# A change to a kernel

A Trainium2 kernel in raw Bass. Each change is traced through the code before it is run; then its result is given, and at the end why.

## The inputs

The reference program's inputs, by name, type and shape:

~~~text
x: float32 [3125, 48]
src: int32 [100000]
dst: int32 [100000]
edge_attr_40: float32 [100000, 40]
edge_type_8: int32 [100000]
edge_weight: float32 [100000]
edge_weight1: float32 [100000, 1]
node_type_119: int32 [3125]
node_vec: float32 [3125]
L0_gnn_Wq: float32 [4, 48, 48]
L0_gnn_gq: float32 [4, 48]
L0_gnn_bq: float32 [4, 48]
L0_gnn_Wk: float32 [4, 48, 48]
L0_gnn_gk: float32 [4, 48]
L0_gnn_bk: float32 [4, 48]
L0_gnn_Wm: float32 [4, 48, 48]
L0_gnn_Wu: float32 [4, 96, 48]
L0_gnn_go: float32 [4, 48]
L0_gnn_bo: float32 [4, 48]
L0_gnn_F1W: float32 [40, 48]
L0_gnn_F1b: float32 [48]
L0_gnn_F2W: float32 [48, 48]
L0_gnn_F2b: float32 [48]
L0_gnn_gn: float32 [48]
L0_gnn_bn: float32 [48]
L0_gnn_emb: float32 [119, 32]
L0_gnn_adapt: float32 [32, 32]
L3_gnn_weight1: float32 [8, 48, 48]
L3_gnn_weight2: float32 [8, 48, 48]
L3_gnn_bias1: float32 [48]
L3_gnn_bias2: float32 [48]
~~~

## The kernel

This version passes the check below. Parts that the changes do not touch are left out, as marked.

~~~python
import math
from contextlib import ExitStack
import numpy as np
import concourse.bass as bass
import concourse.mybir as mybir
F32 = mybir.dt.float32
BF16 = mybir.dt.bfloat16
F16 = mybir.dt.float16
I32 = mybir.dt.int32
ALU = mybir.AluOpType
ACT = mybir.ActivationFunctionType
X = mybir.AxisListType.X
P = 128
# ... lines 14 to 16 left out
RBF = 40
GD = 32
# ... lines 19 to 23 left out
ET = E // EP
PAIRS = NB * NB
G = 4
T = -(-(E // P + PAIRS + (G - 1) * NB) // (4 * G)) * (4 * G)
NG = T // G
PAD = 48
CW, W, NORM, SL, DL, GIDX = 50, 51, 52, 53, 54, 55
GATES = 56
RW = GATES + H
META = GATES - CW
# ... lines 34 to 40 stand in the diff
FIRST = 2048
SW = H + 1
SPB = 10
# ... lines 44 to 49 stand in the diff
        self.engine, self.sem, self.base, self.n = engine, sem, base, 0
    def note(self, instruction):
        self.n += 1
# ... lines 53 to 56 left out
def sort_edges(nc, mem, io):
    KT = 20
    RT = 8
# ... lines 60 to 62 left out
    RSLOTS = 4
# ... lines 64 to 66 left out
    with ExitStack() as ctx:
        def sb(name, shape, dt):
            return ctx.enter_context(nc.sbuf_tensor(name, shape, dt))
# ... lines 70 to 75 left out
        key = sb("key", [EP, ET], F16)
# ... lines 77 to 82 left out
        def sb(name, shape, dt):
            return inner.enter_context(nc.sbuf_tensor(name, shape, dt))
# ... lines 85 to 91 left out
        turn = sb("turn", [EP, ET], F32)
# ... lines 93 to 102 left out
        before = sb("before", [NB, 1], F32)
# ... lines 104 to 114 left out
        s_in = sem("s_in")
# ... lines 116 to 138 left out
        with nc.Block() as block:
            @block.sync
            def _(sp):
                for tile, name in ((src_i, "src"), (dst_i, "dst"), (typ_i, "edge_type_8")):
                    sp.dma_start(tile[:], io[name].rearrange("(p t) -> p t", p=EP)).then_inc(s_in, 16)
                sp.dma_start(wt[:], io["edge_weight"].rearrange("(p t) -> p t", p=EP)).then_inc(s_in, 16)
                sp.dma_start(nrm[:], io["edge_weight1"].rearrange("(p t) o -> p (t o)", p=EP)).then_inc(s_in, 16)
# ... lines 146 to 171 left out
            def _(act):
                act.wait_ge(s_turn, 1)
                nc.scalar.activation(sine, turn[:], ACT.Sin, scale=SIN_SCALE).then_inc(s_sine, 1)
# ... lines 175 to 220 left out
            def _(dve):
                dve.wait_ge(s_in, 80)
# ... lines 223 to 241 left out
                v.tensor_scalar(turn[:], turn[:], -1.0, 1.0, ALU.max, ALU.min).then_inc(s_turn, 1)
# ... lines 243 to 319 left out
        def sb(name, shape, dt):
            return ctx.enter_context(nc.sbuf_tensor(name, shape, dt))
        rec = sb("rec", [EP, RSLOTS, RT, RW], F32)
# ... lines 323 to 328 left out
        part = sb("part", [EP, RT, 2, NB], F32)
# ... lines 330 to 347 left out
        s_turned = sem("s_turned")
# ... lines 349 to 361 left out
        turned = [ps(f"turned{b}", [NB, RT, P], BF16) for b in range(2)]
# ... lines 363 to 367 left out
        with nc.Block() as block:
# ... lines 369 to 423 left out
            def _(pe):
                def lists(n, slot, first):
# ... lines 426 to 428 left out
                        nc.tensor.transpose(turned[b][:, j, 0:EP], ohb[:, b, j], mem["ident_bf"][0:EP, 0:EP])
# ... lines 430 to 435 left out
                    last.then_inc(s_turned, 1)
                def filters(n, slot, first):
                    pe.wait_ge(s_eat[slot], loaded(n, slot, 16, RSLOTS))
# ... lines 439 to 463 left out
            def _(dve):
# ... lines 465 to 469 left out
                def hots(n, slot, first):
# ... lines 471 to 475 left out
                    v.tensor_copy(keyp[:, b], key[:, cols]).then_inc(s_hot, 1)
                    v.tensor_tensor(ohb[:, b], sblk[:, cols].unsqueeze(2).to_broadcast([EP, RT, NB]), iota,
                                    ALU.is_equal).then_inc(s_hot, 1)
                def ranks(n, slot, first):
# ... lines 480 to 482 left out
                    if not first:
                        dve.wait_ge(s_scat[slot], loaded(n, slot, 16 * RT, RSLOTS) - 16 * RT)
                    v.tensor_copy(rec[:, slot, :, CW:GATES], meta[:, cols]).then_inc(s_meta, 1)
# ... lines 486 to 520 left out
def constants(nc, mem):
    with nc.sbuf_tensor("diff", [P, P], F32) as diff, nc.semaphore("s_diff") as s_diff, \
# ... lines 523 to 531 left out
        def _(dve):
# ... lines 533 to 537 left out
            nc.vector.tensor_scalar(mem["apart"][:], diff[:], 0.0, -BIG, ALU.not_equal, ALU.mult).then_inc(s_made, 1)
            nc.vector.memset(mem["cap"][:], CAP).then_inc(s_made, 1)
            dve.wait_ge(s_made, 7)
def tile_tables(nc, mem):
    for name, shape, dt in (("where", [1, NG * WHERE], I32), ("spot", [1, T2], I32), ("goes_on", [P, NG], F32),
                            ("fresh", [P, NG], F32), ("last", [1, NB], I32)):
        mem[name] = nc.alloc_sbuf_tensor("m_" + name, shape, dt)
    with ExitStack() as ctx:
        def sb(name, shape, dt=F32):
            return ctx.enter_context(nc.sbuf_tensor(name, shape, dt))
# ... lines 548 to 563 left out
        with nc.Block() as block:
# ... lines 565 to 569 left out
            def _(dve):
# ... lines 571 to 583 left out
                ch.step(v.tensor_scalar(mem["last"][:], groups[:], 1.0, None, ALU.subtract))
# ... lines 585 to 600 left out
                ch.note(v.tensor_scalar(sums_at[:], blk2, float(SPB), float(512 - SPB * SW), ALU.is_ge, ALU.mult))
                ch.step(v.tensor_scalar(bank[:], blk2, float(2 * SPB), float(512 - SPB * SW), ALU.is_ge, ALU.mult))
                ch.step(v.tensor_tensor(sums_at[:], sums_at[:], bank[:], ALU.add))
# ... lines 604 to 617 stand in the diff
        s_rec, s_oht, s_out = ([room.sem(f"{name}{b}") for b in range(SLOTS)] for name in ("s_rec", "s_oht", "s_out"))
        s_second = room.sem("s_second")
        s_weighted = room.sem("s_weighted")
        s_hs, s_wide, s_hot, s_ptr, s_sums, s_turned, s_acc, s_init = (
            room.sem(n) for n in ("s_hs", "s_wide", "s_hot", "s_ptr", "s_sums", "s_turned", "s_acc", "s_init"))
        def store(engine, tiles):
            def stage(n, b, first):
                _, at = nc.values_load_multi_w_load_instructions(
                    mem["entry"][0:1, bass.ds(n * G + tiles[0], len(tiles))], engines=[engine.engine], min_val=0,
                    max_val=NB * ROW + SPARE - 1,
                    skip_runtime_bounds_check_because="tile_tables takes them from pairs and spare places")
                for k, j in enumerate(tiles):
                    engine.wait_ge(s_acc, n * G + (j + 1))
                    place = mem["ADJ"][bass.ds(at[k], ROW)].rearrange("(p h d) c -> p h d c", p=P, h=2)
                    engine.dma_start(place[:, :, 0], acc[:, b * G + j].rearrange("p (h c) -> p h c", h=2)
                                     ).then_inc(s_out[b], 16)
            return stage
        with nc.Block() as block:
            @block.gpsimd
            def _(pool):
                nc.gpsimd.dma_start(mem["META"], mem["meta"][:]).then_inc(s_second, 16)
                nc.gpsimd.dma_start(mem["PLACE2"], mem["place2"][:]).then_inc(s_second, 16)
                pool.wait_ge(s_second, 32)
            @block.sync
            def _(sp):
                in_turns(sp, [(store(sp, (0, 1, 2, 3)), 0)], SLOTS)
                for b in range(SLOTS):
                    sp.wait_ge(s_out[b], 16 * G * NG // SLOTS)
            @block.scalar
# ... lines 647 to 673 stand in the diff
            @block.tensor
            def _(pe):
                def turn(n, b, first):
                    pe.wait_ge(s_hot, n + 1)
                    if past(n, 2):
# ... lines 679 to 685 stand in the diff
                    pe.wait_ge(s_weighted, n + 1)
# ... lines 687 to 693 stand in the diff
                in_turns(pe, [(turn, 0), (products, 0)], SLOTS)
            @block.vector
# ... lines 696 to 709 stand in the diff
                    for j in range(G):
                        last = v.tensor_scalar(hd[:, b, j], mem["iota_bf"][:], column(b, j, DL), None, ALU.is_equal)
                    last.then_inc(s_hot, 1)
                def add_up(j):
                    def stage(n, b, first):
                        if j == 0:
                            dve.wait_ge(s_sums, n + 1)
                            if not first:
                                dve.wait_ge(s_out[b], loaded(n, b, 16 * G, SLOTS) - 16 * G)
                        if j > 0 or past(n, 1):
                            dve.wait_ge(s_acc, n * G + j)
                        slot = b * G + j
                        v.scalar_tensor_tensor(acc[:, slot], acc[:, (slot - 1) % (SLOTS * G)],
                                               mem["keep"][:, bass.ds(n * G + j, 1)], sums[b % 2][:, j],
                                               ALU.mult, ALU.add).then_inc(s_acc, 1)
                    return stage
                v.memset(acc[:, SLOTS * G - 1], 0.0).then_inc(s_init, 1)
                dve.wait_ge(s_init, 1)
                in_turns(dve, [(sources, 0), (add_up(0), 2), (destinations, 0), (add_up(1), 2), (add_up(2), 2), (add_up(3), 2)], SLOTS)
def scratch(nc):
    def dram(name, shape, dt=F32):
        return nc.dram_tensor(name, shape, dt, kind="Internal").ap()
    mem = {}
    mem["REC"] = dram("REC", [T * P, RW])
    mem["REC_G"] = mem["REC"].rearrange("(g p r) w -> g p (r w)", p=P, r=G)
    mem["REC2"] = dram("REC2", [T2 * P, META - 2])
# ... lines 736 to 742 stand in the diff
                            ("apart", [P, P], BF16), ("upper", [P, P], F32), ("lower", [P, P], F32),
                            ("iota", [P, P], F32), ("iota_bf", [P, P], BF16), ("cap", [P, G], F32)):
        mem[name] = nc.alloc_sbuf_tensor("m_" + name, shape, dt)
    return mem
# ... lines 747 to 754 stand in the diff
        ctx.callback(self.clear)
    def sb(self, name, shape, dt=F32):
        return self.ctx.enter_context(self.nc.sbuf_tensor(self.prefix + name, shape, dt))
# ... lines 758 to 765 left out
def in_turns(engine, stages, slots=2, count=NG):
    most = max(lag for _, lag in stages)
    def turn(n, slot):
        for stage, lag in stages:
            if isinstance(n, int):
                if 0 <= n - lag < count:
                    stage(n - lag, (n - lag) % slots, n - lag < slots)
            else:
                stage(n - lag, (slot - lag) % slots, False)
    start = -(-(most + slots) // slots)
    for n in range(slots * start):
        turn(n, n % slots)
    with engine.Fori(start, count // slots) as i:
        for b in range(slots):
            turn(slots * i + b, b)
    for n in range(count, count + most):
        turn(n, n % slots)
def laps(engine, stages, slots=12, count=NG):
    most = max(lag for _, lag in stages)
    assert most < slots and count % slots == 0
    def turn(n, slot, lap):
        for stage, lag in stages:
            if isinstance(n, int):
                if 0 <= n - lag < count:
                    stage(n - lag, (n - lag) % slots, (n - lag) // slots)
            else:
                stage(n - lag, (slot - lag) % slots, lap if slot >= lag else lap - 1)
    start = -(-(most + slots) // slots)
    for n in range(slots * start):
        turn(n, n % slots, None)
    with engine.Fori(start, count // slots) as i:
        for b in range(slots):
            turn(slots * i + b, b, i)
    for n in range(count, count + most):
        turn(n, n % slots, None)
def loaded(n, slot, each, slots):
    return each * (n // slots) + each if isinstance(n, int) else (each // slots) * (n - slot) + each
def past(n, count):
    return not isinstance(n, int) or n >= count
# ... lines 805 to 854 left out
def turn_nodes(nc, pe, x, w, banks, s_turned, s_copied, ident):
    for q in range(-(-NB // 4)):
# ... lines 857 to 860 left out
        last.then_inc(s_turned, 1)
def copy_turned(nc, act, xT, w, banks, s_turned, s_copied):
    for q in range(-(-NB // 4)):
        n = min(4, NB - 4 * q) * P
        act.wait_ge(s_turned, q + 1)
        nc.scalar.copy(xT[0:w, 4 * q * P:4 * q * P + n], banks[q % 2][0:w, 0:n]).then_inc(s_copied, 1)
QUADS = -(-NB // 4)
def start_nodes(nc, mem, io, tables):
# ... lines 869 to 872 left out
        mem[name] = nc.alloc_sbuf_tensor("m_" + name, shape, dt)
# ... lines 874 to 878 left out
    with ExitStack() as ctx:
        room = Room(nc, ctx, "i_")
# ... lines 881 to 888 left out
        s_turned, s_copied, s_ej, s_dve, s_clip, s_log = (
            room.sem(n) for n in ("s_turned", "s_copied", "s_ej", "s_dve", "s_clip", "s_log"))
# ... lines 891 to 893 left out
        with nc.Block() as block:
# ... lines 895 to 918 left out
            def _(pool):
# ... lines 920 to 923 left out
                for c in range(NB):
                    nc.gpsimd.indirect_dma_start(
                        out=ei[:, c], out_offset=None, in_=io["L0_gnn_emb"],
                        in_offset=bass.IndirectOffsetOnAxis(ap=z[:, c:c + 1], axis=0)).then_inc(s_ei, 16)
# ... lines 928 to 950 left out
                v.tensor_scalar(clipped[:], mem["mult"][:], 1.0, None, ALU.max).then_inc(s_clip, 1)
                dve.wait_ge(s_x, 32)
                ch.note(v.tensor_tensor(gd[:, :, 0:H], mem["x"][:], per_node(mem["mult"][:], H), ALU.mult))
                ch.note(v.tensor_copy(gd[:, :, 80], mem["mult"][:]))
# ... lines 955 to 968 left out
def first_places(pe, mem, values):
    first = pe.snap(values[0] >> 11)
    at = [v.with_bounds(min_val=0, max_val=(NB - 1) * DW) for v in (first, *values[1:])]
# ... lines 972 to 988 left out
def gather(nc, out, hot, table, at, w):
    for k in range(3):
        last = nc.tensor.matmul(out, hot, table[k][:, bass.ds(at, w)], start=(k == 0), stop=(k == 2))
    return last
def zero_sums(nc, mem, sums):
    for c in range(3):
        last = nc.tensor.matmul(sums[:, c, 0:SPB * SW], mem["nothing"][:], mem["zeros"][:], start=True, stop=False,
                                skip_group_check=True)
# ... lines 997 to 1000 left out
def read_sums(nc, v, ch, mem, sums):
    for c in range(3):
        n = min(SPB, NB - c * SPB)
        ch.step(v.tensor_copy(mem["sums"][:, c * SPB:c * SPB + n], sums[:, c, 0:n * SW].rearrange(
            "p (c w) -> p c w", w=SW)))
def gate_pass(nc, mem):
    SLOTS = 12
# ... lines 1008 to 1015 stand in the diff
        scaled = room.sb("scaled", [P, 2, G])
        gated = room.sb("gated", [P, G, H])
# ... lines 1018 to 1020 left out
        parts = room.sb("parts", [P, SW, NG])
        s_in = [room.sem(f"s_in{b}") for b in range(SLOTS)]
        s_got, s_ej, s_cross, s_shift, s_scaled, s_gated, s_msg, s_rest, s_split, s_agg, s_part, s_dve = (
            room.sem(n) for n in ("s_got", "s_ej", "s_cross", "s_shift", "s_scaled", "s_gated", "s_msg", "s_rest",
                                  "s_split", "s_agg", "s_part", "s_dve"))
        got = [room.ps(f"got{b}", [P, G, 113]) for b in range(KEPT)]
        sums = [room.ps(f"sums{b}", [P, 512]) for b in range(2)]
        def upper(ap):
            return ap.bitcast(BF16).rearrange("p (w h) -> p w h", h=2)[:, :, 1]
        with nc.Block() as block:
            @block.sync
# ... lines 1032 to 1043 stand in the diff
                def embeddings(n, b, lap):
                    act.wait_ge(s_got, n + 1)
                    if past(n, KEPT):
                        act.wait_ge(s_split, n - (KEPT - 1))
                        act.wait_ge(s_agg, n - (KEPT - 1))
                    nc.scalar.copy(msg[:, b % KEPT, :, H], got[b % KEPT][:, :, 80])
                    nc.scalar.copy(ejm[:, b % KEPT], got[b % KEPT][:, :, H:81]).then_inc(s_ej, 1)
                def keep_sums(n, b, lap):
                    act.wait_ge(s_agg, n + 1)
                    nc.scalar.copy(parts[:, :, bass.ds(n, 1)].rearrange("p w o -> p (w o)"),
                                   sums[b % 2][:, 0:SW]).then_inc(s_part, 1)
                laps(act, [(keep_sums, 4), (embeddings, 0)], SLOTS)
            @block.tensor
            def _(pe):
                at = {}
                def offsets(n, b, lap):
                    at[b] = load_places(nc, mem, n)
# ... lines 1061 to 1072 stand in the diff
                    if past(n, 2):
                        pe.wait_ge(s_part, n - 1)
# ... lines 1075 to 1081 stand in the diff
            @block.gpsimd
            def _(pool):
                def less_high(n, b, lap):
                    pool.wait_ge(s_msg, n + 1)
                    if past(n, KEPT):
# ... lines 1087 to 1099 left out
            def _(dve):
                v = nc.vector
                def crossed(n, b, lap):
                    dve.wait_ge(s_ej, n + 1)
                    v.tensor_tensor(cross[:], ejm[:, b % KEPT, :, 0:GD], got[b % KEPT][:, :, 81:113], ALU.mult
                                    ).then_inc(s_cross, 1)
                def shifts(n, b, lap):
                    dve.wait_ge(s_cross, n + 1)
# ... lines 1108 to 1117 stand in the diff
                    v.tensor_tensor(msg[:, b % KEPT, :, 0:H], gated[:], got[b % KEPT][:, :, 0:H], ALU.mult
                                    ).then_inc(s_msg, 1)
                laps(dve, [(crossed, 0), (shifted, 1), (shifts, 0), (times_h, 1), (cut_off, 0)], SLOTS)
                dve.wait_ge(s_part, NG)
# ... lines 1122 to 1125 left out
        room = Room(nc, ctx, "ag_")
# ... lines 1127 to 1137 left out
                ch.step(v.tensor_scalar(total[:], mem["sums"][:, :, H], 1e-8, None, ALU.max))
# ... lines 1139 to 1142 left out
def attention_tables(nc, mem, io, layer):
    with ExitStack() as ctx:
        room = Room(nc, ctx, f"t{layer}_")
# ... lines 1146 to 1152 left out
        s_w, s_dve, s_turned, s_copied, s_qk = (room.sem(n) for n in ("s_w", "s_dve", "s_turned", "s_copied", "s_qk"))
# ... lines 1154 to 1156 left out
        with nc.Block() as block:
# ... lines 1158 to 1178 left out
            def _(dve):
# ... lines 1180 to 1191 left out
                in_thirds(v, ch, mem["table_d"], DW, SW + H, ones[:].unsqueeze(2), rest[:, :, 0:1])
                norm(nc, dve, ch, sc, q[:, :, 0:H], q[:, :, 0:H], rows[:, 0], rows[:, 1])
                norm(nc, dve, ch, sc, kk[:, :, 0:H], kk[:, :, 0:H], rows[:, 2], rows[:, 3])
                in_thirds(v, ch, mem["table_d"], DW, 0, kk[:], rest[:])
                in_thirds(v, ch, mem["table_s"], SW3, 0, q[:], rest[:])
def attention_pass(nc, mem, layer):
    SLOTS = 12
# ... lines 1199 to 1206 stand in the diff
        diff = room.sb("diff", [P, 2, G])
        es = room.sb("es", [P, 2, G])
# ... lines 1209 to 1212 left out
        tops = room.sb("tops", [P, NG], BF16)
        parts = room.sb("parts", [P, SW, NG])
        s_in = [room.sem(f"s_in{b}") for b in range(SLOTS)]
        s_got, s_key, s_prod, s_raw, s_mt, s_top, s_ref, s_less, s_diff, s_es, s_msg = (
            room.sem(n) for n in ("s_got", "s_key", "s_prod", "s_raw", "s_mt", "s_top", "s_ref", "s_less",
# ... lines 1218 to 1221 left out
        gotd = [wide[b][:, 0:2 * G * SW].rearrange("p (g w) -> p g w", w=2 * SW) for b in range(KEPT)]
        refs = [wide[b][:, 2 * G * SW:2 * G * SW + G] for b in range(KEPT)]
        gotq = [room.ps(f"gotq{b}", [P, G, SW]) for b in range(2)]
        mt = room.ps("mt", [P, G, P])
        sums = room.ps("sums", [P, 512])
        def upper(ap):
            return ap.bitcast(BF16).rearrange("p (w h) -> p w h", h=2)[:, :, 1]
        with nc.Block() as block:
            @block.sync
# ... lines 1231 to 1242 stand in the diff
                at = {}
                def offsets(n, b, lap):
                    if b < SLOTS - 1:
                        at[b] = load_places(nc, mem, n)
                def own_offsets(n, b, lap):
                    if b == SLOTS - 1:
                        at[b] = load_places(nc, mem, n)
                def first_addresses(n, b, lap):
                    if not isinstance(n, int):
                        pe.to_reg((n - 3) * 2 + tops_at)
                    at[b] = at[b], first_places(pe, mem, at[b])
# ... lines 1254 to 1280 stand in the diff
                    pe.wait_ge(s_split, n + 1)
                    if past(n, 1):
                        pe.wait_ge(s_part, n)
# ... lines 1284 to 1290 stand in the diff
                          (other_addresses, 1), (first_gathers, 1), (offsets, 0), (last_gathers, 1)], SLOTS)
            @block.scalar
            def _(act):
# ... lines 1294 to 1296 left out
                def messages(n, b, lap):
# ... lines 1298 to 1300 left out
                    for j in range(G):
                        last = nc.scalar.activation(msg[:, b % KEPT, j], gotd[b % KEPT][:, j, SW:2 * SW], ACT.Copy,
                                                    scale=es[:, b % 2, j:j + 1])
                    last.then_inc(s_msg, 1)
                def keep_sums(n, b, lap):
                    act.wait_ge(s_agg, n + 1)
                    nc.scalar.copy(parts[:, :, bass.ds(n, 1)].rearrange("p w o -> p (w o)"),
                                   sums[:, 0:SW]).then_inc(s_part, 1)
                laps(act, [(keep_sums, 6), (exponent, 3), (messages, 3)], SLOTS)
            @block.gpsimd
            def _(pool):
                def less_high(n, b, lap):
                    pool.wait_ge(s_msg, n + 1)
# ... lines 1314 to 1325 left out
                laps(pool, [(less_high, 3), (less_middle, 3)], SLOTS)
            @block.vector
            def _(dve):
# ... lines 1329 to 1335 stand in the diff
                    v.tensor_tensor(prod[:], key[:], gotq[b % 2][:], ALU.mult).then_inc(s_prod, 1)
                def totals(n, b, lap):
                    dve.wait_ge(s_prod, n + 1)
                    v.tensor_reduce(raw[:, b % KEPT], prod[:], X, ALU.add).then_inc(s_raw, 1)
                def top(n, b, lap):
                    dve.wait_ge(s_mt, n + 1)
                    v.tensor_reduce(tops[:, bass.ds(n, 1)], mt[:].rearrange("p j e -> p (j e)"), X, ALU.max
                                    ).then_inc(s_top, 1)
                def differences(n, b, lap):
                    dve.wait_ge(s_ref, n + 1)
                    if past(n, 2):
                        dve.wait_ge(s_es, n - 1)
                    v.tensor_tensor(diff[:, b % 2], raw[:, b % KEPT], refs[b % KEPT], ALU.subtract
                                    ).then_inc(s_less, 1)
                def capped(n, b, lap):
                    dve.wait_ge(s_less, n + 1)
# ... lines 1352 to 1358 stand in the diff
            @block.scalar
            def _(act):
                act.wait_ge(s_scale, 1)
                nc.scalar.activation(scale, scale, ACT.Exp).then_inc(s_exp, 1)
            @block.vector
            def _(dve):
# ... lines 1365 to 1371 left out
                v.tensor_scalar(scale, scale, 20.0, None, ALU.min).then_inc(s_scale, 1)
# ... lines 1373 to 1377 left out
def add_groups(nc, dve, ch, mem, parts, carry):
    v = nc.vector
    last = []
    for w in range(SW):
        ch.note(v.tensor_tensor_scan(parts[:, w], carry, parts[:, w], 0.0, ALU.mult, ALU.add))
        if w % 6 == 2 and len(last) < NB:
            c = len(last)
            _, at = nc.values_load_multi_w_load_instructions(
# ... lines 1386 to 1390 left out
        ch.note(v.tensor_copy(mem["sums"][:, c], parts[:, :, bass.ds(last[c], 1)].rearrange("p w o -> p (w o)")))
    dve.wait_ge(ch.sem, ch.base + ch.n)
def update(nc, mem, io, layer):
    with ExitStack() as ctx:
        room = Room(nc, ctx, f"u{layer}_")
# ... lines 1396 to 1403 left out
        s_w, s_dve, s_turned, s_copied, s_turned2, s_copied2, s_mean, s_m, s_mc, s_z = (
            room.sem(n) for n in ("s_w", "s_dve", "s_turned", "s_copied", "s_turned2", "s_copied2", "s_mean", "s_m",
# ... lines 1406 to 1410 left out
        with nc.Block() as block:
# ... lines 1412 to 1416 left out
            def _(act):
                copy_turned(nc, act, hT, H, banks, s_turned, s_copied)
                copy_turned(nc, act, mT, H, banks, s_turned2, s_copied2)
                for q in range(QUADS):
                    n = min(4, NB - 4 * q) * P
                    act.wait_ge(s_m, q + 1)
                    nc.scalar.copy(aT[:, 4 * q * P:4 * q * P + n], mbank[q % 2][:, 0:n]).then_inc(s_mc, 1)
# ... lines 1424 to 1445 left out
            def _(dve):
                v = nc.vector
                ch = Chain(dve, s_dve)
                ch.step(v.tensor_scalar(den[:], mem["sums"][:, :, H], 1e-10, None, ALU.add))
                ch.step(v.reciprocal(den[:], den[:]))
                v.tensor_tensor(mean[:], mem["sums"][:, :, 0:H], per_node(den[:], H), ALU.mult).then_inc(s_mean, 1)
# ... lines 1452 to 1462 left out
        room = Room(nc, ctx, f"r{k}_")
# ... lines 1464 to 1474 left out
def propagate(nc, mem, half, steps, degrees, chunks):
    SLOTS = 3
# ... lines 1477 to 1479 left out
    SIDE = P // 2
# ... lines 1481 to 1485 left out
    with ExitStack() as ctx:
        room = Room(nc, ctx, f"p{half}_")
# ... lines 1488 to 1514 left out
        with nc.Block() as block:
# ... lines 1516 to 1522 left out
            def _(pool):
                def fetch(n):
# ... lines 1525 to 1527 left out
                    nc.gpsimd.dma_start(numbers_of[b], mem["META"][:, cols]).then_inc(s_chunk[b], 16)
                    nc.gpsimd.dma_start(places_of[b], mem["PLACE2"][:, cols]).then_inc(s_chunk[b], 16)
                fetch(0)
                for n in range(len(chunks)):
# ... lines 1532 to 1536 left out
                    for t in range(CHUNK):
                        nc.gpsimd.indirect_dma_start(
                            out=mem["REC2"], out_offset=bass.IndirectOffsetOnAxis(ap=places_of[b][:, t:t + 1], axis=0),
                            in_=numbers_of[b][:, t, NORM - CW:META], in_offset=None).then_inc(s_second[b], 16)
# ... lines 1541 to 1543 left out
            def _(pe):
# ... lines 1545 to 1552 left out
                def products(k, s):
                    if s in HELD:
                        source = held[:, HELD.index(s)]
                        pe.wait_ge(s_held[HELD.index(s)], 16)
                    else:
                        m = PASSING.index(s)
                        source = row[:, m % SLOTS]
                        pe.wait_ge(s_row[m % SLOTS], k * (16 * LAPS) + 16 * (m // SLOTS) + 16)
                    for g, own in enumerate(HALVES):
                        if s == own[0]:
                            pe.wait_ge(s_f, k * BACKS + 2 * g + 2)
                    for q in range(FOURS):
                        for odd in range(2):
                            n = len(blocks(q, odd))
                            if n:
                                at = (8 * q + odd) * P
                                last = nc.tensor.matmul(
                                    acc[odd * SIDE:(odd + 1) * SIDE, q, 0:n * P].rearrange("w (c e) -> w c e", e=P),
                                    feats[:, s],
                                    source.rearrange("p (c e) -> p c e", e=P)[:, 8 * q + odd:8 * q + odd + 2 * n - 1:2],
                                    start=s == 0, stop=False, skip_group_check=True)
                    if s not in HELD:
                        last.then_inc(s_used, 1)
                    elif s == NB - 1:
                        last.then_inc(s_sum, 1)
                with pe.Fori(0, rounds) as k:
                    for s in range(NB):
                        products(k, s)
                    for g, own in enumerate(HALVES):
                        pe.wait_ge(s_up, k * FOURS + own[-1] // 8 + 1)
                        pe.sem_inc(s_tick, 1)
                        for odd in range(2):
                            at = odd * SIDE
# ... lines 1586 to 1610 left out
            def _(dve):
# ... lines 1612 to 1621 left out
                for odd in range(2):
                    for q in range(FOURS):
                        n = len(blocks(q, odd)) * P
                        if n:
                            dve.wait_ge(s_x, odd * FOURS + q + 1)
                            out = add[odd * SIDE:odd * SIDE + H, q * 512:q * 512 + n]
                            got = acc[odd * SIDE:odd * SIDE + H, q, 0:n]
# ... lines 1629 to 1679 left out
def relation_nodes(nc, mem, io):
    with ExitStack() as ctx:
        room = Room(nc, ctx, "q_")
# ... lines 1683 to 1688 left out
        s_w, s_turned, s_copied, s_h1, s_h1c, s_h2, s_h2c, s_out = (
# ... lines 1690 to 1747 left out
def relation_pass(nc, mem):
    SLOTS = 6
    with ExitStack() as ctx:
        room = Room(nc, ctx, "l_")
        rec = room.sb("rec", [P, SLOTS, G, GATES - NORM])
# ... lines 1753 to 1755 left out
        s_in = [room.sem(f"s_in{b}") for b in range(SLOTS)]
        s_got = [room.sem(f"s_got{b}") for b in range(SLOTS)]
        s_msg, s_agg, s_dve, s_zero, s_tick = (room.sem(n) for n in ("s_msg", "s_agg", "s_dve", "s_zero", "s_tick"))
        sums = room.ps("sums", [P, 3, 512])
        table = mem["H2"].rearrange("n (r w) -> (n r) w", w=H)
        with nc.Block() as block:
            @block.sync
            def _(sp):
                def load(n, b, lap):
                    if past(n, SLOTS):
                        sp.wait_ge(s_msg, n - (SLOTS - 1))
                    sp.dma_start(rec[:, b], mem["REC2_G"][bass.ds(n, 1)].rearrange("g p (j w) -> p (g j) w", w=META - 2)).then_inc(s_in[b], 16)
# ... lines 1768 to 1783 left out
            def _(pe):
                def add(n, b, lap):
                    pe.wait_ge(s_msg, n + 1)
                    at = spots(nc, mem, n)
# ... lines 1788 to 1812 left out
def finish(nc, mem, io, out):
    with ExitStack() as ctx:
        room = Room(nc, ctx, "f_")
        b2 = room.sb("b2", [P, H])
        result = room.sb("result", [P, NB, H])
        s_w, s_dve, s_done, s_out = (room.sem(n) for n in ("s_w", "s_dve", "s_done", "s_out"))
# ... lines 1819 to 1841 left out
    mem = scratch(nc)
# ... lines 1843 to 1870 left out
def kernel(**inputs):
# ... lines 1872 to 1879 left out
    turned = np.ascontiguousarray(arrays["in_edge_attr_40"].reshape(EP, ET, RBF).transpose(2, 1, 0))
# ... lines 1881 to 1886 left out
~~~

## The check

Each version is built for the chip and then run in the instruction-level simulator with its race detector on. The run must end, and the outputs must be finite and agree with the reference within bounds. A version can fail by a data race, a semaphore race, a deadlock, NaN or inf, wrong values, a read of memory that it has not written, or a refusal by the build. The simulator fills memory that was never written with NaN and refuses most reads of bytes that still belong to an earlier tile.

## Change 1, to the kernel above

~~~diff
--- before.py
+++ after.py
@@ -34,7 +34,7 @@
 BIG = 2.0 ** 100
 DW = 98
 SW3 = 49
-SPARE = 4 * G
+SPARE = 6 * G
 T2 = -(-(E // P + NB) // (6 * G)) * (6 * G)
 NG2 = T2 // G
 WHERE = G
@@ -44,6 +44,8 @@
 CHUNK = 50
 ROW = 2 * P * NB
 HOT = 3
+HOTS = G * HOT * P // 2
+ALL = HOTS + G * RW
 CAP = 60.0
 class Chain:
     def __init__(self, engine, sem, base=0):
@@ -604,14 +606,14 @@
                 ch.step(v.scalar_tensor_tensor(sums_at[:], blk2, float(SW), sums_at[:], ALU.mult, ALU.add))
                 ch.step(v.tensor_copy(mem["spot"][:], sums_at[:]))
 def adjacency(nc, mem):
-    SLOTS = 4
+    SLOTS = 6
     with ExitStack() as ctx:
         room = Room(nc, ctx, "a_")
-        rec = room.sb("rec", [P, SLOTS, G, META])
         hd = room.sb("hd", [P, SLOTS, G, P], BF16)
         hs_wide = room.sb("hs_wide", [P, 2, G, P])
         hd_weighted = room.sb("hd_weighted", [P, 2, G, P])
-        turned = room.sb("turned", [P, SLOTS, G, HOT, P], BF16)
+        both = room.sb("both", [P, SLOTS, ALL])
+        turned, rec = hot_tiles(both, SLOTS), records(both, SLOTS)
         acc = room.sb("acc", [P, SLOTS * G, 2 * P])
         ptr = [room.ps(f"ptr{b}", [P, G, 2, P], BF16) for b in range(2)]
         sums = [room.ps(f"sums{b}", [P, G, 2 * P]) for b in range(2)]
@@ -647,27 +649,28 @@
             def _(act):
                 def load(n, b, first):
                     if not first:
-                        act.wait_ge(s_weighted, n - 3)
-                    act.dma_start(rec[:, b], numbers(mem, n, CW, GATES)).then_inc(s_rec[b], 16)
+                        act.wait_ge(s_oht[b], loaded(n, b, 16, SLOTS) - 16)
+                    act.dma_start(both[:, b, HOTS:ALL],
+                                  mem["REC_G"][bass.ds(n, 1)].rearrange("g p w -> p (g w)")).then_inc(s_rec[b], 16)
                 def widen(n, b, first):
                     act.wait_ge(s_hs, n + 1)
                     if past(n, 2):
                         act.wait_ge(s_sums, n - 1)
-                    nc.scalar.copy(hs_wide[:, b % 2], turned[:, b, :, 2]).then_inc(s_wide, 1)
+                    nc.scalar.copy(hs_wide[:, b % 2], turned[b][:, :, 2]).then_inc(s_wide, 1)
                 def weighted(n, b, first):
                     act.wait_ge(s_hot, n + 1)
                     for j in range(G):
                         last = nc.scalar.activation(hd_weighted[:, b % 2, j], hd[:, b, j], ACT.Copy,
-                                                    scale=rec[:, b, j, W - CW:W - CW + 1])
+                                                    scale=rec[b][:, j, W:W + 1])
                     last.then_inc(s_weighted, 1)
                 def store_turned(n, b, first):
                     act.wait_ge(s_ptr, n + 1)
                     if not first:
                         act.wait_ge(s_oht[b], loaded(n, b, 16, SLOTS) - 16)
-                    nc.scalar.copy(turned[:, b, :, 0:2], ptr[b % 2][:]).then_inc(s_turned, 1)
+                    nc.scalar.copy(turned[b][:, :, 0:2], ptr[b % 2][:]).then_inc(s_turned, 1)
                     act.wait_ge(s_turned, n + 1)
                     act.dma_start(mem["OHT"][bass.ds(n, 1)].rearrange("g p c -> p (g c)"),
-                                  turned[:, b].rearrange("p g k c -> p (g k c)")).then_inc(s_oht[b], 16)
+                                  both[:, b]).then_inc(s_oht[b], 16)
                 in_turns(act, [(load, 0), (widen, 2), (weighted, 2), (store_turned, 3)], SLOTS)
                 for b in range(SLOTS):
                     act.wait_ge(s_oht[b], 16 * NG // SLOTS)
@@ -679,7 +682,7 @@
                         pe.wait_ge(s_turned, n - 1)
                     for j in range(G):
                         nc.tensor.transpose(ptr[b % 2][:, j, 0], hd[:, b, j], mem["ident_bf"][:])
-                        last = nc.tensor.transpose(ptr[b % 2][:, j, 1], turned[:, b, j, 2], mem["ident_bf"][:])
+                        last = nc.tensor.transpose(ptr[b % 2][:, j, 1], turned[b][:, j, 2], mem["ident_bf"][:])
                     last.then_inc(s_ptr, 1)
                 def products(n, b, first):
                     pe.wait_ge(s_wide, n + 1)
@@ -687,7 +690,7 @@
                     if past(n, 2):
                         pe.wait_ge(s_acc, G * (n - 1))
                     for j in range(G):
-                        nc.tensor.matmul(sums[b % 2][:, j, 0:P], turned[:, b, j, 2], hd[:, b, j], start=True, stop=True)
+                        nc.tensor.matmul(sums[b % 2][:, j, 0:P], turned[b][:, j, 2], hd[:, b, j], start=True, stop=True)
                         last = nc.tensor.matmul(sums[b % 2][:, j, P:2 * P], hs_wide[:, b % 2, j],
                                                 hd_weighted[:, b % 2, j], start=True, stop=True)
                     last.then_inc(s_sums, 1)
@@ -696,14 +699,14 @@
             def _(dve):
                 v = nc.vector
                 def column(b, j, at):
-                    return rec[:, b, j, at - CW:at - CW + 1]
+                    return rec[b][:, j, at:at + 1]
                 def sources(n, b, first):
                     dve.wait_ge(s_rec[b], loaded(n, b, 16, SLOTS))
                     if not first:
-                        dve.wait_ge(s_sums, n - 3)
+                        dve.wait_ge(s_sums, n - (SLOTS - 1))
                         dve.wait_ge(s_oht[b], loaded(n, b, 16, SLOTS) - 16)
                     for j in range(G):
-                        last = v.tensor_scalar(turned[:, b, j, 2], mem["iota_bf"][:], column(b, j, SL), None,
+                        last = v.tensor_scalar(turned[b][:, j, 2], mem["iota_bf"][:], column(b, j, SL), None,
                                                ALU.is_equal)
                     last.then_inc(s_hs, 1)
                 def destinations(n, b, first):
@@ -736,7 +739,7 @@
     mem["REC2_G"] = mem["REC2"].rearrange("(g p r) w -> g p (r w)", p=P, r=G)
     mem["META"] = dram("META", [EP, ET, META])
     mem["PLACE2"] = dram("PLACE2", [EP, ET], I32)
-    mem["OHT"] = dram("OHT", [NG, P, G * HOT * P], BF16)
+    mem["OHT"] = dram("OHT", [NG, P, ALL])
     mem["H2"] = dram("H2", [NB * P, RELS * H])
     mem["ADJ"] = dram("ADJ", [(NB + 2) * ROW, P])
     for name, shape, dt in (("ident_bf", [P, P], BF16), ("ident_hf", [P, P], F16), ("ident", [P, P], F32),
@@ -747,8 +750,10 @@
 def early(nc, ctx, mem, tiles):
     for name, shape, dt in tiles:
         mem[name] = ctx.enter_context(nc.sbuf_tensor("m_" + name, shape, dt, side="right"))
-def numbers(mem, n, a, b):
-    return mem["REC_G"][bass.ds(n, 1)].rearrange("g p (j w) -> p (g j) w", w=RW)[:, :, a:b]
+def hot_tiles(both, slots):
+    return [both[:, b, 0:HOTS].bitcast(BF16).rearrange("p (g k c) -> p g k c", k=HOT, c=P) for b in range(slots)]
+def records(both, slots):
+    return [both[:, b, HOTS:ALL].rearrange("p (g w) -> p g w", w=RW) for b in range(slots)]
 class Room:
     def __init__(self, nc, ctx, prefix):
         self.nc, self.ctx, self.prefix, self.sems = nc, ctx, prefix, []
@@ -1008,8 +1013,8 @@
     KEPT = 4
     with ExitStack() as ctx:
         room = Room(nc, ctx, "g_")
-        rec = room.sb("rec", [P, SLOTS, G, RW - CW])
-        hot = room.sb("hot", [P, SLOTS, G, HOT, P], BF16)
+        both = room.sb("both", [P, SLOTS, ALL])
+        hot, rec = hot_tiles(both, SLOTS), records(both, SLOTS)
         ejm = room.sb("ejm", [P, KEPT, G, GD + 1])
         cross = room.sb("cross", [P, G, GD])
         shift = room.sb("shift", [P, G])
@@ -1032,12 +1037,9 @@
             def _(sp):
                 def load(n, b, lap):
                     if past(n, SLOTS):
-                        sp.wait_ge(s_msg, n - (SLOTS - 1))
-                    sp.dma_start(rec[:, b], numbers(mem, n, CW, RW)).then_inc(s_in[b], 16)
-                    if past(n, SLOTS):
                         sp.wait_ge(s_agg, n - (SLOTS - 1))
-                    sp.dma_start(hot[:, b].rearrange("p g k c -> p (g k c)"),
-                                 mem["OHT"][bass.ds(n, 1)].rearrange("g p w -> p (g w)")).then_inc(s_in[b], 16)
+                    sp.dma_start(both[:, b], mem["OHT"][bass.ds(n, 1)].rearrange("g p w -> p (g w)")
+                                 ).then_inc(s_in[b], 16)
                 laps(sp, [(load, 0)], SLOTS)
             @block.scalar
             def _(act):
@@ -1061,12 +1063,12 @@
                 def addresses(n, b, lap):
                     at[b] = other_places(pe, mem, at[b], first_places(pe, mem, at[b]))
                 def gathers(n, b, lap):
-                    pe.wait_ge(s_in[b], 32 * lap + 32)
+                    pe.wait_ge(s_in[b], 16 * lap + 16)
                     if past(n, KEPT):
                         pe.wait_ge(s_msg, n - (KEPT - 1))
                     for j in range(G):
-                        gather(nc, got[b % KEPT][:, j, 0:81], hot[:, b, j, 0], mem["table_d"], at[b][j], 81)
-                        last = gather(nc, got[b % KEPT][:, j, 81:113], hot[:, b, j, 1], mem["table_s"], at[b][G], GD)
+                        gather(nc, got[b % KEPT][:, j, 0:81], hot[b][:, j, 0], mem["table_d"], at[b][j], 81)
+                        last = gather(nc, got[b % KEPT][:, j, 81:113], hot[b][:, j, 1], mem["table_s"], at[b][G], GD)
                     last.then_inc(s_got, 1)
                 def add(n, b, lap):
                     pe.wait_ge(s_split, n + 1)
@@ -1075,7 +1077,7 @@
                     for j in range(G):
                         thirds = (upper(msg[:, b % KEPT, j]), upper(rest[:, b % KEPT, j]), least[:, b % KEPT, j])
                         for k in range(3):
-                            last = nc.tensor.matmul(sums[b % 2][:, 0:SW], hot[:, b, j, 2], thirds[k],
+                            last = nc.tensor.matmul(sums[b % 2][:, 0:SW], hot[b][:, j, 2], thirds[k],
                                                     start=(j == 0 and k == 0), stop=(j == G - 1 and k == 2))
                     last.then_inc(s_agg, 1)
                 laps(pe, [(offsets, 0), (add, 4), (addresses, 0), (gathers, 0)], SLOTS)
@@ -1108,10 +1110,10 @@
                     v.tensor_reduce(shift[:], cross[:], X, ALU.add).then_inc(s_shift, 1)
                 def cut_off(n, b, lap):
                     dve.wait_ge(s_shift, n + 1)
-                    v.tensor_tensor(scaled[:, b % 2], shift[:], rec[:, b, :, 0], ALU.mult).then_inc(s_scaled, 1)
+                    v.tensor_tensor(scaled[:, b % 2], shift[:], rec[b][:, :, CW], ALU.mult).then_inc(s_scaled, 1)
                 def shifted(n, b, lap):
                     dve.wait_ge(s_scaled, n + 1)
-                    v.tensor_tensor(gated[:], rec[:, b, :, GATES - CW:RW - CW],
+                    v.tensor_tensor(gated[:], rec[b][:, :, GATES:RW],
                                     scaled[:, b % 2].unsqueeze(2).to_broadcast([P, G, H]), ALU.add).then_inc(s_gated, 1)
                 def times_h(n, b, lap):
                     dve.wait_ge(s_gated, n + 1)
@@ -1199,8 +1201,8 @@
     KEPT = 4
     with ExitStack() as ctx:
         room = Room(nc, ctx, f"s{layer}_")
-        rec = room.sb("rec", [P, SLOTS, G, SW])
-        hot = room.sb("hot", [P, SLOTS, G, HOT, P], BF16)
+        both = room.sb("both", [P, SLOTS, ALL])
+        hot, rec = hot_tiles(both, SLOTS), records(both, SLOTS)
         key = room.sb("key", [P, G, SW])
         prod = room.sb("prod", [P, G, SW])
         raw = room.sb("raw", [P, KEPT, G])
@@ -1231,12 +1233,9 @@
             def _(sp):
                 def load(n, b, lap):
                     if past(n, SLOTS):
-                        sp.wait_ge(s_raw, n - (SLOTS - 1))
-                    sp.dma_start(rec[:, b], numbers(mem, n, 0, SW)).then_inc(s_in[b], 16)
-                    if past(n, SLOTS):
                         sp.wait_ge(s_agg, n - (SLOTS - 1))
-                    sp.dma_start(hot[:, b].rearrange("p g k c -> p (g k c)"),
-                                 mem["OHT"][bass.ds(n, 1)].rearrange("g p w -> p (g w)")).then_inc(s_in[b], 16)
+                    sp.dma_start(both[:, b], mem["OHT"][bass.ds(n, 1)].rearrange("g p w -> p (g w)")
+                                 ).then_inc(s_in[b], 16)
                 laps(sp, [(load, 0)], SLOTS)
             @block.tensor
             def _(pe):
@@ -1254,27 +1253,27 @@
                 def other_addresses(n, b, lap):
                     at[b] = other_places(pe, mem, *at[b])
                 def first_gathers(n, b, lap):
-                    pe.wait_ge(s_in[b], 32 * lap + 32)
+                    pe.wait_ge(s_in[b], 16 * lap + 16)
                     if past(n, KEPT):
                         pe.wait_ge(s_msg, n - (KEPT - 1))
                     for j in range(G - 1):
-                        gather(nc, gotd[b % KEPT][:, j], hot[:, b, j, 0], mem["table_d"], at[b][j], 2 * SW)
-                        gather(nc, gotq[b % 2][:, j], hot[:, b, j, 1], mem["table_s"], at[b][G], SW)
+                        gather(nc, gotd[b % KEPT][:, j], hot[b][:, j, 0], mem["table_d"], at[b][j], 2 * SW)
+                        gather(nc, gotq[b % 2][:, j], hot[b][:, j, 1], mem["table_s"], at[b][G], SW)
                 def last_gathers(n, b, lap):
-                    gather(nc, gotd[b % KEPT][:, G - 1], hot[:, b, G - 1, 0], mem["table_d"], at[b][G - 1], 2 * SW)
-                    gather(nc, gotq[b % 2][:, G - 1], hot[:, b, G - 1, 1], mem["table_s"], at[b][G], SW
+                    gather(nc, gotd[b % KEPT][:, G - 1], hot[b][:, G - 1, 0], mem["table_d"], at[b][G - 1], 2 * SW)
+                    gather(nc, gotq[b % 2][:, G - 1], hot[b][:, G - 1, 1], mem["table_s"], at[b][G], SW
                            ).then_inc(s_got, 1)
                 def turn_scores(n, b, lap):
                     pe.wait_ge(s_raw, n + 1)
                     for j in range(G):
-                        nc.tensor.matmul(mt[:, j], mem["apart"][:], hot[:, b, j, 1], start=True, stop=False)
+                        nc.tensor.matmul(mt[:, j], mem["apart"][:], hot[b][:, j, 1], start=True, stop=False)
                         last = nc.tensor.matmul(mt[:, j], upper(raw[:, b % KEPT, j:j + 1]).to_broadcast([P, P]),
                                                 mem["ident_bf"][:], start=False, stop=True)
                     last.then_inc(s_mt, 1)
                 def gather_tops(n, b, lap):
                     pe.wait_ge(s_top, n + 1)
                     for j in range(G):
-                        last = nc.tensor.matmul(refs[b % KEPT][:, j:j + 1], hot[:, b, j, 1],
+                        last = nc.tensor.matmul(refs[b % KEPT][:, j:j + 1], hot[b][:, j, 1],
                                                 tops[:, bass.ds(n, 1)], start=True, stop=True)
                     last.then_inc(s_ref, 1)
                 def add(n, b, lap):
@@ -1284,7 +1283,7 @@
                     for j in range(G):
                         thirds = (upper(msg[:, b % KEPT, j]), upper(rest[:, b % KEPT, j]), least[:, b % KEPT, j])
                         for k in range(3):
-                            last = nc.tensor.matmul(sums[:, 0:SW], hot[:, b, j, 2], thirds[k],
+                            last = nc.tensor.matmul(sums[:, 0:SW], hot[b][:, j, 2], thirds[k],
                                                     start=(j == 0 and k == 0), stop=(j == G - 1 and k == 2))
                     last.then_inc(s_agg, 1)
                 laps(pe, [(own_offsets, 1), (add, 7), (first_addresses, 1), (gather_tops, 4), (turn_scores, 3),
@@ -1329,7 +1328,7 @@
                 v = nc.vector
                 def keys(n, b, lap):
                     dve.wait_ge(s_got, n + 1)
-                    v.scalar_tensor_tensor(key[:], rec[:, b], 0.1, gotd[b % KEPT][:, :, 0:SW],
+                    v.scalar_tensor_tensor(key[:], rec[b][:, :, 0:SW], 0.1, gotd[b % KEPT][:, :, 0:SW],
                                            ALU.mult, ALU.add).then_inc(s_key, 1)
                 def products(n, b, lap):
                     dve.wait_ge(s_key, n + 1)
@@ -1352,7 +1351,7 @@
                     v.tensor_tensor(diff[:, b % 2], diff[:, b % 2], mem["cap"][:], ALU.min).then_inc(s_diff, 1)
                 laps(dve, [(keys, 1), (differences, 3), (products, 1), (capped, 3), (totals, 1), (top, 2)],
                      SLOTS)
-        late = rec[:].rearrange("p s j w -> p (s j w)")
+        late = both[:].rearrange("p s w -> p (s w)")
         most, best = late[:, 0:NG], late[:, NG:2 * NG]
         scale = late[:, 2 * NG:4 * NG].rearrange("p (k g) -> p k g", g=NG)
         with nc.Block() as block:
~~~

### Trace

1. Hunks in order.
 - `SPARE` goes from 16 to 24 rows. `HOTS` and `ALL` are new.
 - `adjacency`: `SLOTS` goes 4 to 6. `rec` and `turned` become views of one fp32 tile `both`. `hd` and `acc` grow. Per-slot semaphores `s_rec`, `s_oht` and `s_out` become six each.
 - ACT `load` waits on `s_oht[b]` instead of `s_weighted`, and fetches whole records. `store_turned` stores `both[:, b]`.
 - PE and DVE get new index forms. `sources` waits `s_sums` at `n - (SLOTS - 1)`.
 - `OHT` becomes fp32 `[NG, P, ALL]`. `numbers` is replaced by `hot_tiles` and `records`.
 - `gate_pass` and `attention_pass`: one load per slot, with `s_in` counted 16 per lap. `late` views `both`.

2. Shapes. `SW3 = 49` and `DW = 98` match SW = 49, so H = 48 and RW = 104. HOTS = 4·3·128/2 = 768 floats, which bitcast to 1536 bf16 = G·HOT·P. ALL = 768 + 4·104 = 1184 floats, 4736 bytes. Both views start on 4-byte boundaries, so the operand starts are legal. The OHT store and load both move 1184 fp32 values, and both halves of a slot have writers: the REC_G load for the records, DVE and ACT for the hot tiles.

3. Column indices. `column` used `at - CW` on a tile that started at CW; it now uses `at` on the full record. `W:W + 1`, `CW`, `GATES:RW` and `0:SW` shift the same way. All agree.

4. Space. In gate_pass the two old tiles took 10368 + 36864 = 47232 bytes, and `both` takes 56832. In attention 46272 becomes 56832. In adjacency 41344 becomes 6144 + 4096 + 4096 + 28416 + 24576 = 67328. The resident tables are left out, so no total can be formed. The adjacency room ends above the other two rooms' single tile, but their other tiles are not all printed.

5. Does NG divide by 6? `laps` asserts `count % slots == 0` with slots = 12 and count = NG in gate_pass, and that version passes. So NG is a multiple of 12, and `count // slots` with 6 loses nothing. The closing waits `16 * NG // SLOTS` and `16 * G * NG // SLOTS` are exact as well.

6. Gate and attention loads. One DMA per lap adds 16, and PE waits `16 * lap + 16`. The refill waits only `s_agg >= n - 11`, meaning add(n-12) is done. Are the DVE reads of `rec` done by then? In gate_pass, `shifted` precedes `times_h`, which raises s_msg; less_high waits for s_msg, and `add` waits for s_split behind it (the intermediate lines are partly left out). In attention, `keys` precedes s_raw, s_mt, s_top and the messages. The one remaining wait covers both halves.

7. Does `late` fit? It needs 4·NG floats. The old tile had 12·4·49 = 2352 floats and sufficed; the new one has 14208. It closes.

8. The loop form in adjacency. For ACT, most = 3 and start = ceil(9/6) = 2; for DVE, most = 2 and start = 2. So n = 0 to 11 are Python integers, and from n = 12 on n is a register expression in `engine.Fori(start, count // slots)`.

9. Does `loaded` survive six slots? Its line is `return each * (n // slots) + each if isinstance(n, int) else (each // slots) * (n - slot) + each`. With 4 slots and each = 16, 16 // 4 = 4, and 4·(n - slot) = 16 per lap, exact. With 6 slots, 16 // 6 = 2, and n - slot = 6·lap, so the value is 12·lap + 16 instead of 16·lap + 16. For each = 64, 64 // 6 = 10 gives 60·lap + 64 instead of 64·lap + 64. The integer form for n < 12 stays right.

10. Run for slot 0, `dve.wait_ge(s_rec[b], loaded(n, b, 16, SLOTS))`. Needed: 48, 64, 80 at laps 2, 3, 4. Waited: 40, 52, 64.
 - Lap 2: the count is 32 after two loads, so 40 is met only during the third load, at eight of sixteen engine increments. The Trainium skill (DMA: Bandwidth & Descriptors) says only the full 16 means that all data landed.
 - Lap 3: 52 needs at least 4 of the fourth load's 16.
 - Lap 4, n = 24: 64 is already met by the load of n = 18. DVE need not wait for load(24) at all.

11. Does lap 4 exist? `zero_sums` and `read_sums` use three banks of SPB = 10 with `min(SPB, NB - c * SPB)`, so NB exceeds 20 and PAIRS is at least 441. T exceeds 441, and NG at G = 4 is above 110, more than 18 laps of 6. It is reached, and the deficit grows by 4 each lap.

12. Does another wait order `sources(24)` after load(24)? It also waits `s_sums >= 19` and `s_oht[0] >= 48`. The first says products(18) finished. The second, itself too small (64 is needed), concerns stores. Neither is raised by the load of n = 24. `column(b, j, SL)` therefore reads `rec[0]` while the load on ACT's queue writes `both[:, 0, HOTS:ALL]`. Nothing orders the two.

13. The other users of `loaded`. ACT `load` waits `12·lap` on `s_oht[b]` instead of `16·lap`. At lap 4 that is 48, met by the store of lap 2, so the load may overwrite records that the store of n = 18 is still reading. Both DMAs are issued from ACT, but the Trainium skill (DMA: Bandwidth & Descriptors) says that DMAs through one engine or queue are not ordered. `sources` and `store_turned` have the same short wait before rewriting `turned[b]`. In `add_up(0)`, `s_out[b]` is waited at 60·lap; at lap 4 that is 240 of 256, one store short, so `acc` may be rewritten under a store.

14. Could the short waits hang instead? They are all lower than the exact values, which the counts do reach, so no wait becomes unreachable. A semaphore-race report is conceivable, because 40 or 52 falls inside one DMA's increments, but the unordered read and write of `both` is the substance.

15. `SPARE` = 24 with `place[:, :, 0]`, which takes every NB-th row: distinct offsets stay disjoint if NB >= 24. NB is not printed, so this stays open. The highest start, NB·ROW + 23, plus ROW lies inside (NB + 2)·ROW.

16. Weighing. The floor division in `loaded` is certain on every build with six slots. It first loosens the register-form waits from n = 12 and removes the order outright by n = 24. The forecast is a data race in `adjacency`, on `both` between the record load and the DVE read or the OHT store, ahead of any value comparison. Space and NB are unproved risks behind it.

Verdict before the run: it fails with a data race (chance of passing: 4 in 100).

### Result

The version failed with a semaphore race.

~~~text
SemaphoreRace: Activation (I-39452) waits for semaphore $156 a_s_oht0 >= 24, which can be met part-way through Activation (I-2949) (incremented it to 32): on hardware the wait may pass before all of it has landed.
~~~

## Trying a fix

Steps 9 and 13 found this. On Activation, the record load and `store_turned` both wait `12 * lap` on `s_oht[b]`; lap 2 gives 24 where 32 is needed, inside the second store's increments. Six-slot waits need the lap itself, which `laps` passes; `loaded` stays exact for four slots.

~~~diff
--- before.py
+++ after.py
@@ -648,7 +648,7 @@
             @block.scalar
             def _(act):
-                def load(n, b, first):
-                    if not first:
-                        act.wait_ge(s_oht[b], loaded(n, b, 16, SLOTS) - 16)
+                def load(n, b, lap):
+                    if past(n, SLOTS):
+                        act.wait_ge(s_oht[b], 16 * lap)
                     act.dma_start(both[:, b, HOTS:ALL],
                                   mem["REC_G"][bass.ds(n, 1)].rearrange("g p w -> p (g w)")).then_inc(s_rec[b], 16)
@@ -664,13 +664,13 @@
                                                     scale=rec[b][:, j, W:W + 1])
                     last.then_inc(s_weighted, 1)
-                def store_turned(n, b, first):
+                def store_turned(n, b, lap):
                     act.wait_ge(s_ptr, n + 1)
-                    if not first:
-                        act.wait_ge(s_oht[b], loaded(n, b, 16, SLOTS) - 16)
+                    if past(n, SLOTS):
+                        act.wait_ge(s_oht[b], 16 * lap)
                     nc.scalar.copy(turned[b][:, :, 0:2], ptr[b % 2][:]).then_inc(s_turned, 1)
                     act.wait_ge(s_turned, n + 1)
                     act.dma_start(mem["OHT"][bass.ds(n, 1)].rearrange("g p c -> p (g c)"),
                                   both[:, b]).then_inc(s_oht[b], 16)
-                in_turns(act, [(load, 0), (widen, 2), (weighted, 2), (store_turned, 3)], SLOTS)
+                laps(act, [(load, 0), (widen, 2), (weighted, 2), (store_turned, 3)], SLOTS)
                 for b in range(SLOTS):
                     act.wait_ge(s_oht[b], 16 * NG // SLOTS)
@@ -701,9 +701,9 @@
                 def column(b, j, at):
                     return rec[b][:, j, at:at + 1]
-                def sources(n, b, first):
-                    dve.wait_ge(s_rec[b], loaded(n, b, 16, SLOTS))
-                    if not first:
+                def sources(n, b, lap):
+                    dve.wait_ge(s_rec[b], 16 * lap + 16)
+                    if past(n, SLOTS):
                         dve.wait_ge(s_sums, n - (SLOTS - 1))
-                        dve.wait_ge(s_oht[b], loaded(n, b, 16, SLOTS) - 16)
+                        dve.wait_ge(s_oht[b], 16 * lap)
                     for j in range(G):
                         last = v.tensor_scalar(turned[b][:, j, 2], mem["iota_bf"][:], column(b, j, SL), None,
@@ -715,9 +715,9 @@
                     last.then_inc(s_hot, 1)
                 def add_up(j):
-                    def stage(n, b, first):
+                    def stage(n, b, lap):
                         if j == 0:
                             dve.wait_ge(s_sums, n + 1)
-                            if not first:
-                                dve.wait_ge(s_out[b], loaded(n, b, 16 * G, SLOTS) - 16 * G)
+                            if past(n, SLOTS):
+                                dve.wait_ge(s_out[b], 16 * G * lap)
                         if j > 0 or past(n, 1):
                             dve.wait_ge(s_acc, n * G + j)
@@ -729,5 +729,5 @@
                 v.memset(acc[:, SLOTS * G - 1], 0.0).then_inc(s_init, 1)
                 dve.wait_ge(s_init, 1)
-                in_turns(dve, [(sources, 0), (add_up(0), 2), (destinations, 0), (add_up(1), 2), (add_up(2), 2), (add_up(3), 2)], SLOTS)
+                laps(dve, [(sources, 0), (add_up(0), 2), (destinations, 0), (add_up(1), 2), (add_up(2), 2), (add_up(3), 2)], SLOTS)
 def scratch(nc):
     def dram(name, shape, dt=F32):
~~~

Every record, hot-tile and `acc` wait in `adjacency` now counts whole multiples of 16, or of 64 for `s_out`, on every lap. `laps` keeps the turn order, and its lag, smaller than six, selects `lap - 1` correctly. Left risks are the 24 spare places if `NB` is below 24, and whole-record reads of columns whose writers are partly left out. These are less likely than a pass. Chance of passing: 77 in 100.

The patched version passed the check.

The run confirms the exact per-lap waits; the patched version was not run on a chip. The patch cures the fault and gives up no printed part of the change. No run tested the hunks apart. The forecast's "Every record, hot-tile and `acc` wait" is too wide: the `s_sums` and `s_acc` waits count by ones. `loaded` still floors for any new slot count that does not divide `each`, and an assert there would catch it.

## Why change 1 failed

The deciding rule is in the message and the Trainium skill (DMA: Bandwidth & Descriptors): only the full 16 means that all data landed. A chip would be exposed too (not run): behind the partial counts, `sources` and `store_turned` may rewrite `turned[b]` while engines of the earlier store still read it, and `sources` may read `rec[b]` before the whole record load has landed. Before the change, four slots divided 16 and 64, which protected `store_turned`, `sources` and `add_up`; the call in `load` is new, since that stage waited on `s_weighted`.

The trace in hindsight. Steps 9 and 10 reached the cause, with right numbers. Step 14 went wrong: "A semaphore-race report is conceivable, because 40 or 52 falls inside one DMA's increments, but the unordered read and write of `both` is the substance."

It assumed that the memory conflict would be reported ahead of the wait. Step 10 put the complete loss of order only at n = 24, whereas partial values are asked for from the first register trip on. Step 13 began the `s_oht` count at lap 4 and so passed over the value in the message. It also said too widely that DMAs of one queue are not ordered: within one ring, that is one queue of one DMA engine, a later packet's write does come after an earlier packet's read, so the record load could only overwrite what the store still reads where different engines carry the two. Step 16 then ranked the later fault first. Steps 8 and 16 also counted turns as if every stage had lag 0: `store_turned`, three turns behind, is in register form from n = 9, where it asks 12 of `s_oht[3]` against 16, and `add_up(0)` from n = 10.

The lost order on the record loads, the OHT stores and `acc` is the second damage of the same formula. The patched version lacks it: all those waits are exact there. The space and `SPARE` doubts of steps 4 and 15 did not materialise: the patch touches neither, and the patched version passed.

To carry over. When a slot count changes, check that every per-lap wait formula still divides exactly in its register form. If a wait falls off the multiples of 16 that a DMA semaphore reaches, it can be met part-way through a DMA. That is a semaphore race unless something else already orders that DMA before the wait. A deficit that grows per lap, as here, gives such a value on an early trip, before the order is lost altogether.
